# A change to a kernel

A Trainium2 kernel in raw Bass. Each change is traced through the code before it is run; then its result is given, and at the end why.

## The inputs

From the reference program:

~~~python
kernel_name = 'mk_flamingo_gated_d2_seqx_r8_1b9f37'
~~~

The reference program's inputs, by name, type and shape:

~~~text
x: float32 [16, 128, 256]
ctx_1024: float32 [16, 128, 128]
mask_BxS2_bf1: bool [16, 128]
g_xattn: float32 [2]
g_ffn: float32 [2]
L0_xattn_Wq: float32 [256, 2048]
L0_xattn_Wk: float32 [128, 2048]
L0_xattn_Wv: float32 [128, 2048]
L0_xattn_Wo: float32 [2048, 256]
L0_xattn_gq: float32 [128]
L0_xattn_gk: float32 [128]
L0_ffn_gate_W_packed: int32 [2048, 128]
L0_ffn_gate_scales: float32 [2048, 8]
L0_ffn_up_W_packed: int32 [2048, 128]
L0_ffn_up_scales: float32 [2048, 8]
L0_ffn_down_W_packed: int32 [256, 1024]
L0_ffn_down_scales: float32 [256, 64]
L1_xattn_Wq: float32 [256, 2048]
L1_xattn_Wk: float32 [128, 1024]
L1_xattn_Wv: float32 [128, 1024]
L1_xattn_Wo: float32 [2048, 256]
L1_ffn_W_router: float32 [8, 256]
L1_ffn_W_sgate: float32 [1, 256]
L1_ffn_Ws_gate_up: float32 [256, 1408]
L1_ffn_Ws_down: float32 [704, 256]
L1_ffn_We_gate_up: float32 [8, 256, 352]
L1_ffn_We_down: float32 [8, 176, 256]
~~~

## The kernel

This version passes the check below. Parts that the changes do not touch are left out, as marked.

~~~python
from contextlib import ExitStack
import concourse.bass as bass
from concourse import mybir
F32 = mybir.dt.float32
F32R = mybir.dt.float32r
I32 = mybir.dt.int32
U8 = mybir.dt.uint8
F8 = mybir.dt.float8e3
ALU = mybir.AluOpType
ACT = mybir.ActivationFunctionType
AX = mybir.AxisListType
P = 128
# ... lines 13 to 15 left out
H = 16
# ... lines 17 to 19 left out
QH = 4
NQ = H // QH
# ... lines 22 to 24 left out
I_SH, I_MOE, E = 704, 176, 8
# ... lines 26 to 59 left out
    def __init__(self, nc, core, name, tiles=None):
        self.nc, self.core = nc, core
# ... lines 62 to 100 left out
class EarlyWeights:
    def __init__(self, nc, core, offset, a):
        def at(name, shape, first):
            return nc.alloc_sbuf_tensor_at(name, shape, F32, offset=offset + 4 * first)
# ... lines 105 to 114 left out
def prepare_second(nc, core, Wq, w, a, early, norm):
    kv, rep = SKV, H // SKV
    nq_t, nk_t, nv_t = KD * H // 4, kv // 4, kv // 4
    with ExitStack() as ctx:
# ... lines 119 to 127 left out
        filled, hi_done, drained, split_done = (sem(n) for n in ("bank_filled", "hi_done", "transposes_drained", "split_done"))
# ... lines 129 to 139 left out
        with nc.Block() as block:
# ... lines 141 to 151 left out
            def _(pe):
                for n, (kind, i) in enumerate(units):
# ... lines 154 to 186 left out
                    last.then_inc(filled, 1)
# ... lines 188 to 194 left out
            def _(act):
                for n, (kind, i) in enumerate(units):
                    act.wait_ge(filled, n + 1)
# ... lines 198 to 219 left out
def quad_order(j):
    text = """
        K0 S1 Kc0 X0 EX0 Sm1 W0 R0 Kq0 K1 K2 W1 Rp0 K3 EX1 Kc1 Kq1 Kc2 Kr0 Kc3 X1 T0 R1 Th0 Kq2 S2 Kr1 Tl0 Kq3
        Q0 C0 Rp1 T1 Q1 Kr2 S3 Qv0 Kr3 Sm2 Ch0 KN0 QT0 Cl0 Th1 Qv1 KH0 Qq0 W2 EX2 Sm3 QTc0 Tl1 Q2 R2 Qr0 EX3 C1
        Rp2 Qq1 QT1 Qv2 Q3 Ch1 R3 Qr1 T2 QTc1 Cl1 Qv3 Qq2 Qr2 KT0 Th2 KH1 Tl2 CT0 KTc0 W3 KH2 KT1 Rp3 QT2 C2 Qq3
        KH3 LNA0 KTc1 E0 QTc2 Ch2 E1 T3 KT2 Th3 KTc2 KT3 KTc3 Qp0 Qp1 Qp2 Cl2 QT3 Tl3 QTc3 LNB0 C3 Qr3 Ch3
        CT1 Cl3 Qp3 CN0 S4 Sm4"""
    only = {"LNA": 2, "LNB": 2, "X": 3, "CT": 2, "CN": NQ - 1, "E": NQ}
    order = []
    for word in text.split():
        name, i = word.rstrip("01234"), int(word[-1])
        if only.get(name, j) == j:
            order.append((name, i % GB, j + i // GB))
    return order
def second_order():
    early = {(0, 0): "LA0", (0, 1): "LA1", (0, 2): "PL0", (0, 3): "E0 E1", (1, 0): "NA0", (1, 1): "NA1", (1, 2): "LB0", (1, 3): "LB1", (2, 0): "LB2",
             (2, 1): "LB3", (2, 2): "X0 X1", (3, 1): "CM0"}
    late = {(0, 0): "RQ1", (0, 1): "RK0 LA2 LA3", (0, 2): "PL1", (0, 3): "SC0", (1, 0): "LM0 SC1", (1, 1): "NA2 NA3 SC2", (1, 2): "NM0 SC3",
            (1, 3): "NB0 NB1", (2, 0): "NB2 NB3", (2, 1): "NX0 NX1", (2, 3): "RT0 RL0", (3, 1): "RS0", (3, 2): "RQ0", (3, 3): "CN0"}
    early_last = {(0, 2): "PL0", (0, 3): "E0 E1", (1, 0): "NA0", (1, 1): "NA3"}
    late_last = {(0, 0): "RQ1", (0, 1): "RK0", (0, 2): "PL1", (0, 3): "SC0", (1, 0): "NA1 NA2 SC1", (1, 1): "NM0 SC2", (1, 2): "NB0 NB1 SC3",
                 (1, 3): "NB2 NB3", (2, 0): "NX0 NX1", (2, 1): "RT0 RL0", (2, 2): "RS0", (2, 3): "RQ0"}
    final = """
        T0 Th0 Tl0 W0 EX1 S2 R1 Rp1 Sm2 C0 Ch0 Cl0 EA2 RQ1
        T1 Th1 Tl1 W1 EX2 S3 R2 Rp2 Sm3 SH0 C1 Ch1 Cl1 EA3 RK0
        T2 Th2 Tl2 PL0 W2 EX3 R3 Rp3 SH1 C2 Ch2 Cl2 SH2 XF0 WB0
        T3 Th3 Tl3 W3 SH3 WB1 C3 Ch3 Cl3 WB2 SH4 XF1 WB3 SH5 PL1 E0 E1"""
    order = []
    def heads(names, i, k):
        group, j = divmod(k + i // GB - 1, NQ)
        if k + i // GB < G * NQ:
            order.extend((group, name, i % GB, j + 1) for name in names.split())
    def project(i, k):
        group, j = divmod(k - 1, NQ)
        if k < G * NQ:
            order.extend((group, name, i, j) for name in ("Q", "Qc"))
    def beside(words, g, routed):
        for word in words.split():
            name, i = word[:-1], int(word[-1])
            if name in ROUTE:
                if routed >= 0:
                    order.append((routed + 1, name, i, NQ - 1))
            elif name in NEXT:
                if g + 1 < G:
                    order.append((g, name, i, NQ - 1))
            elif g:
                order.append((g - 1, name, i, NQ))
    beside("LB0 LB1 LB2 LB3 X0 X1", -1, -1)
    for i in range(GB):
        project(i, 0)
    heads("S Sm EA EX", 0, 0)
    heads("S Sm EA", 1, 0)
    beside("CM0 CN0", -1, -1)
    order.append((0, "SR", 0, NQ - 1))
    heads("R Rp", 0, 0)
    project(0, 1)
    project(1, 1)
    for k in range(G * NQ - 1):
        g, q = divmod(k, NQ)
        routed = g - 1 if q else g - 2
        for i in range(GB):
            ahead, behind = ((early_last, late_last) if g == G - 1 else (early, late))
            heads("T Th Tl", i, k)
            beside(ahead.get((q, i), ""), g, routed)
            if k:
                heads("W", i, k)
            heads("EX", i + 1, k)
            heads("S", i + 2, k)
            heads("R Rp", i + 1, k)
            heads("Sm", i + 2, k)
            heads("C Ch Cl", i, k)
            beside(" ".join(w for w in behind.get((q, i), "").split() if w[:-1] != "SC"), g, routed)
            beside(" ".join(w for w in behind.get((q, i), "").split() if w[:-1] == "SC"), g, g - 2)
            heads("EA", i + 2, k)
            project(*((i + 2, k + 1) if i < 2 else (i - 2, k + 2)))
    for word in final.split():
        name, i = word.rstrip("0123456789"), int(word[-1])
        if name in ROUTE:
            order.append((G - 1, name, i, NQ - 1))
        elif name in ("SH", "XF", "WB", "E"):
            order.append((G - 1, name, i, NQ))
        else:
            heads(name, i, G * NQ - 1)
    return order
# ... lines 304 to 312 stand in the diff
    pre = NQ - 1
# ... lines 314 to 327 stand in the diff
    return {"start": start, "first": first, "body": body, "last": last}
def with_weights(order, behind):
    out = []
    for name, i, j in order:
        out.append((name, i, j))
        for word in behind.get(f"{name}{i}", "").split():
            out.append((word[:-1], int(word[-1]), 0))
    return out
def attention(nc, core, block, layer, w, a, gate_up, norm, norm_after, packed, router):
    L = layer
    ctx_dram = a["ctx_1024"]
    with ExitStack() as ctx:
        def sb(name, shape, dt=F32):
            return ctx.enter_context(nc.sbuf_tensor(f"{name}_a{L}", shape, dt))
        def pair(name, shape):
            return [sb(f"{name}_{p}", shape, F32R) for p in ("hi", "lo")]
        sems = {}
        def sem(name):
            if name not in sems:
                sems[name] = core.sem(f"{name}_a{L}")
            return sems[name]
        q = sb("q", [P, 2, QH, N])
        probs = sb("probs", [P, 2, QH, P])
        pt = pair("pt", [P, QH * P])
        pc = pair("pc", [P, 2, GB, QH, P])
        xt = w["xt"] if L == 1 else pair("xt", [P, KD, N])
        cn = pair("cn", [P, GB, P])
        ctx_raw = sb("ctx_raw", [P, GB, P])
        xn = sb("xn", [P, GB, D])
        nmax = sb("nmax", [P, 2, QH])
        nbias = sb("nbias", [P, 2, QH])
        den = sb("den", [P, 2, QH])
        rden = sb("rden", [P, 2, QH])
        if L == 0:
            q_tok = sb("q_tok", [P, 2, QH * P])
            q_sq = sb("q_sq", [P, 2, QH * P])
            k_raw = sb("k_raw", [P, GB, QH * P])
            k_sq = sb("k_sq", [P, 2, QH * P])
            kt = sb("kt", [P, GB, QH * P])
            ct = pair("ct", [P, GB, P])
            small = sb("small", [P, 6])
            k_ss = sb("k_ss", [P, GB * QH])
            k_r = sb("k_r", [P, GB * QH])
            q_ss = sb("q_ss", [P, GB, QH])
            q_r = sb("q_r", [P, 2, GB, QH])
        else:
            cm = sb("cm", [P, GB, P])
            scores = probs
        out_bank = core.bank[0:2]
        proj_bank, s_bank, t_bank, c_bank = core.bank[2:4], core.bank[4:6], core.bank[6], core.bank[7]
        root = float(P) ** -0.5
        def out_of(b):
            return out_bank[b // 2][:, b % 2 * D:(b % 2 + 1) * D]
        def quads(g, j):
            return g * NQ + j
        def nth(per, m, i):
            return m * per + (i + 1)
        def round_of(name, g, j):
            if name in PROJ:
                return quads(g, j + 1)
            if name in NEXT:
                return g + 1
            if name in ROUTE:
                return max(g - 1, 0)
            if name == "E":
                return g
            if name in WEIGHTS:
                return 0
            return quads(g, j)
        per = {"X": 2, "CT": 2, "K": 4, "Q": 4, "KT": 4, "QT": 4, "NX": 2, "SR": 1, "RT": 1, "RK": 1, "XF": 2, "VT": 4, "VO": 8}
        filled = {n: sem(f"{n.lower()}_filled") for n in per if n not in ROUTE and n != "XF" and (L == 0 or n not in WEIGHTS)}
        released = {"X": sem("x_split"), "CT": sem("ct_split"), "K": sem("k_copied"), "KT": sem("kt_copied"),
                    "Q": sem("q_tok_copied" if L == 0 else "q_copied"), "QT": sem("q_copied")}
        if L == 0:
            released.update({"VT": sem("vt_copied"), "VO": sem("vo_split")})
            orders = orders_of()
            rings = {}
            for part, order in orders.items():
                ring = [s for s in order if s[0] in RING]
                shift = len(ring) % 2 if part == "start" else 0
                rings[part] = ring, {s: (n + shift) % 2 for n, s in enumerate(ring)}
            assert all(len(rings[part][0]) % 2 == 0 and rings[part][0][-2:] == rings["body"][0][-2:] for part in ("first", "body"))
# ... lines 410 to 414 left out
        def walk(emit):
            if L == 0:
                for s in orders["start"]:
                    emit("start", -1, *s)
                for s in orders["first"]:
                    emit("first", 0, *s)
# ... lines 421 to 428 left out
        def bank_of(part, g, name, i, j):
            fill = (DRAINED.get(name, name), i, j)
# ... lines 431 to 434 left out
        def _(sp):
# ... lines 436 to 439 left out
            if L == 0:
# ... lines 441 to 458 left out
                for t in range(2, NQ):
# ... lines 460 to 470 left out
            sp.wait_ge(filled["Q"], 4 * G * NQ)
# ... lines 472 to 476 left out
        def _(pe):
            def bank_free(part, g, step):
# ... lines 479 to 490 left out
                elif part == "first":
# ... lines 492 to 497 left out
            def step(part, g, name, i, j):
# ... lines 499 to 507 left out
                if name == "X":
# ... lines 509 to 512 left out
                elif name == "VT":
# ... lines 514 to 517 left out
                elif name == "VO":
# ... lines 519 to 523 left out
                elif name == "CT":
# ... lines 525 to 530 left out
                elif name == "K":
                    if i % 2 == 0:
                        pe.wait_ge(sem("ct_split"), nth(2, g + (j + 1) // NQ, i // 2))
                    t = (j + 1) % NQ
# ... lines 535 to 538 left out
                elif name == "Q":
                    if i == 0:
                        pe.wait_ge(sem("x_split"), nth(2, g + (j + 1) // NQ, 1))
                        if L == 0:
                            pe.wait_ge(sem("wq_split"), (j + 1) % NQ + 1)
                    h = (j + 1) % NQ * QH + i
                    cols = slice((j + 1) % NQ * QH * P, ((j + 1) % NQ + 1) * QH * P)
                    for k in range(KD if L == 0 else 0):
                        last = three_pass(nc, bank[:, :], [a[:, k, i * P:(i + 1) * P] for a in xt], [a[:, k, cols] for a in w["q"]],
                                          k == 0, k == KD - 1)
                    for k in range(KD if L == 1 else 0):
                        last = three_pass(nc, bank[:, :], [a[:, k, h * P:(h + 1) * P] for a in w["q"]], [a[:, k, :] for a in xt],
                                          k == 0, k == KD - 1)
                elif name == "KT":
                    pe.wait_ge(sem("kh_ready"), nth(4, m, i))
                    for h in range(QH):
                        last = nc.tensor.transpose(bank[:, h * P:(h + 1) * P], k_raw[:, i, h * P:(h + 1) * P], core.ident[:, :])
                elif name == "QT":
                    pe.wait_ge(sem("q_tok_copied"), nth(4, m, i))
                    for h in range(QH):
                        last = nc.tensor.transpose(bank[:, h * P:(h + 1) * P], q_tok[:, i % 2, h * P:(h + 1) * P], core.ident[:, :])
                elif name == "S":
                    if i == 0:
                        pe.wait_ge(sem("q_copied"), nth(4, quads(g, j), 3))
                        if L == 0:
                            pe.wait_ge(sem("kt_copied"), nth(4, quads(g, j), 3))
                    bank = s_bank[i % 2]
                    if L == 1:
                        batch = (g + j // NQ) * GB + i
                        keys = w["ctx_t"][:, bass.ds(batch * P, P)]
                    for h in range(QH):
                        last = nc.tensor.matmul(bank[:, h * P:(h + 1) * P], q[:, j % 2, h, i * P:(i + 1) * P],
                                                kt[:, i, h * P:(h + 1) * P] if L == 0 else keys, start=True, stop=True)
                    last.then_inc(sem("s_filled"), 1)
                    return
                elif name == "T":
                    pe.wait_ge(sem("probs_scaled"), nth(4, m, i))
                    for h in range(QH):
                        last = nc.tensor.transpose(t_bank[:, h * P:(h + 1) * P], probs[:, i % 2, h, :], core.ident[:, :])
                    last.then_inc(sem("t_filled"), 1)
                    return
                elif name == "C":
                    if i == 0 and j == NQ:
                        pe.wait_ge(sem("cn_ready"), g + 2)
                    pe.wait_ge(sem("pt_ready"), nth(4, m, i))
                    pe.wait_ge(sem("pc_ready"), m * 4 + i + credit("pc_ready"))
                    last = three_pass(nc, c_bank[:, :], [a[:, i, :] for a in cn], [a[:, :] for a in pt], True, True)
                    last.then_inc(sem("c_filled"), 1)
                    return
                elif name == "W":
                    if i == 0:
                        pe.wait_ge(sem("pc_ready"), nth(4, m - 1, GB - 1) + credit("pc_ready"))
                    if i == 0 and j == 1:
                        pe.wait_ge(sem("out_read"), 2 * g + credit("out_read"))
                    if L == 0 and i % 2 == 0:
                        pe.wait_ge(sem("vo_split"), (j - 1) * 2 + i // 2 + 1)
                    hh = (j - 1) * QH + i
                    for b in range(GB):
                        last = three_pass(nc, out_of(b), [a[:, (j - 1) % 2, b, i, :] for a in pc], [a[:, hh, :] for a in w["vo"]],
                                          hh == 0 and b % 2 == 0, hh == H - 1 and b % 2 == 1)
                    last.then_inc(sem("w_done"), 1)
                    return
                elif name == "WB":
                    pe.wait_ge(sem("pc_ready"), nth(4, m - 1, i) + credit("pc_ready"))
                    for h in range(QH):
                        last = three_pass(nc, out_of(i), [a[:, (j - 1) % 2, i, h, :] for a in pc], [a[:, H - QH + h, :] for a in w["vo"]],
                                          False, h == QH - 1 and i % 2 == 1)
                    last.then_inc(sem("w_done"), 1)
                    return
                else:
                    return
                last.then_inc(filled[name], 1)
            step.engine = pe
            walk(step)
        @block.scalar
        def _(act):
            def step(part, g, name, i, j):
                m = round_of(name, g, j)
                fill = DRAINED.get(name, name)
                bank = bank_of(part, g, name, i, j)
                if name in ROUTE:
                    router.scalar_step(act, name, m, i, bank)
                elif name == "XF":
                    gate_up.tokens_hi(act, 0, i, bank)
# ... lines 623 to 629 stand in the diff
                elif name == "CT":
                    nc.scalar.activation(flat(ct[0][:, 2 * i:2 * i + 2, :]), bank[:, 0:2 * P], ACT.Copy).then_inc(sem("ct_hi_ready"), 1)
                elif name == "WK":
                    act.wait_ge(sem(f"wk_loaded{i}"), 16)
                    cols = slice(i * QH * P, (i + 1) * QH * P)
                    nc.scalar.activation(w["k"][0][:, cols], w["k_raw"][:, cols], ACT.Copy).then_inc(sem("wk_hi"), 1)
                elif name == "WQ":
# ... lines 637 to 645 stand in the diff
                        nc.scalar.activation(core.gates[:, :], small[:, 0:4], ACT.Tanh).then_inc(sem("gates_made"), 1)
                elif name == "KTc":
                    if part == "start" and i == 0:
                        act.wait_ge(sem("gain_made"), 1)
                    nc.scalar.activation(kt[:, i, :], bank[:, :], ACT.Copy, scale=w["gain"][:, 0:1]).then_inc(sem("kt_copied"), 1)
                elif name == "Qq":
                    act.wait_ge(sem("q_tok_copied"), nth(4, m, i))
                    nc.scalar.activation(q_sq[:, i % 2, :], q_tok[:, i % 2, :], ACT.Square).then_inc(sem("q_squared"), 1)
                elif name == "QTc":
                    nc.scalar.activation(q[:, (j + 1) % 2, :, i * P:(i + 1) * P], bank[:, :].rearrange("p (h t) -> p h t", t=P),
                                         ACT.Copy).then_inc(sem("q_copied"), 1)
                elif name == "Qc":
                    nc.scalar.activation(q[:, (j + 1) % 2, i, :], bank[:, :], ACT.Copy).then_inc(sem("q_copied"), 1)
                elif name == "Kq":
                    act.wait_ge(sem("k_summed"), nth(4, m, i) - 2 + credit("k_summed"))
                    act.wait_ge(sem("k_copied"), nth(4, m, i))
                    nc.scalar.activation(k_sq[:, i % 2, :], k_raw[:, i, :], ACT.Square).then_inc(sem("k_squared"), 1)
                elif name in ("EX", "EA"):
                    act.wait_ge(sem("bias_ready"), nth(4, m, i))
                    for h in range(QH) if L == 0 else range(1) if name == "EA" else range(1, QH):
                        scale = q_r[:, j % 2, i, h:h + 1] if L == 0 else root
                        last = nc.scalar.activation(probs[:, i % 2, h, :], s_bank[i % 2][:, h * P:(h + 1) * P] if L == 0 else scores[:, i % 2, h, :], ACT.Exp,
                                                    bias=nbias[:, i % 2, h:h + 1], scale=scale, accum_out=den[:, i % 2, h:h + 1])
                    if name == "EX":
                        last.then_inc(sem("exp_done"), 1)
                elif name == "Th":
                    act.wait_ge(sem("t_filled"), nth(4, m, i))
                    nc.scalar.activation(pt[0][:, :], t_bank[:, :], ACT.Copy).then_inc(sem("pt_hi_ready"), 1)
                elif name == "Ch":
                    act.wait_ge(sem("c_filled"), nth(4, m, i))
                    nc.scalar.activation(flat(pc[0][:, j % 2, i, :, :]), c_bank[:, :], ACT.Copy).then_inc(sem("pc_hi_ready"), 1)
                elif name == "CN":
                    if L == 0:
                        act.wait_ge(sem("ctx_loaded"), m * 16 + 16)
                        src = ctx_raw
                    else:
                        act.wait_ge(sem("ctx_masked"), m + 1)
                        src = cm
                    nc.scalar.activation(flat(cn[0][:, :, :]), flat(src[:, :, :]), ACT.Copy).then_inc(sem("cn_hi_ready"), 1)
            step.engine = act
            walk(step)
        @block.vector
        def _(dve):
            def step(part, g, name, i, j):
                m = round_of(name, g, j)
                fill = DRAINED.get(name, name)
                bank = bank_of(part, g, name, i, j)
                if name in ROUTE:
                    router.vector_step(dve, name, m, i, bank)
                elif name == "XF":
                    gate_up.tokens_lo(dve, 0, i, bank)
                elif name == "SH":
                    gate_up.weights_lo(dve, i)
                elif name == "LNF":
                    norm_after.statistics(dve, 0)
                elif name == "LNA":
                    if L == 0:
                        dve.wait_ge(core.x_loaded[part != "start"], 16 if part == "start" else 16 * (G - 1))
                    norm.statistics(dve, m)
                elif name == "LNB":
                    norm.normalise(dve, m, xn, sem("xn_ready"))
                elif name == "LA":
                    norm.batch_statistics(m, i)
                elif name == "LM":
                    norm.moments(dve, m)
                elif name == "LB":
                    norm.normalise_batch(dve, m, i, xn, sem("xn_ready"))
                elif name == "X":
                    dve.wait_ge(sem("x_hi_ready"), nth(2, m, i))
                    nc.vector.tensor_tensor(xt[1][:, i, :], bank[:, :], f32(xt[0][:, i, :]), ALU.subtract).then_inc(sem("x_split"), 1)
                elif name == "CT":
                    dve.wait_ge(sem("ct_hi_ready"), nth(2, m, i))
                    hi, lo = (flat(c[:, 2 * i:2 * i + 2, :]) for c in ct)
                    nc.vector.tensor_tensor(lo, bank[:, 0:2 * P], f32(hi), ALU.subtract).then_inc(sem("ct_split"), 1)
                elif name == "WK":
                    dve.wait_ge(sem("wk_hi"), i + 1)
                    cols = slice(i * QH * P, (i + 1) * QH * P)
                    nc.vector.tensor_tensor(w["k"][1][:, cols], w["k_raw"][:, cols], f32(w["k"][0][:, cols]), ALU.subtract).then_inc(sem("wk_split"), 1)
                elif name == "WQ":
# ... lines 725 to 731 stand in the diff
                elif name == "Qv":
                    dve.wait_ge(filled["Q"], nth(4, m, i))
                    nc.vector.tensor_copy(q_tok[:, i % 2, :], bank[:, :]).then_inc(sem("q_tok_copied"), 1)
                elif name == "Kc":
                    dve.wait_ge(filled["K"], nth(4, m, i))
                    nc.vector.tensor_copy(k_raw[:, i, :], bank[:, :]).then_inc(sem("k_copied"), 1)
                elif name == "Kr":
                    dve.wait_ge(sem("k_squared"), nth(4, m, i))
                    nc.vector.tensor_reduce(k_ss[:, i * QH:(i + 1) * QH], k_sq[:, i % 2, :].rearrange("p (h d) -> p h d", d=P), AX.X,
                                            ALU.add).then_inc(sem("k_summed"), 1)
                elif name == "KN":
                    if part == "start":
                        dve.wait_ge(sem("gains_loaded"), 32)
                        nc.vector.scalar_tensor_tensor(out=w["gain"][:, :], in0=small[:, 4:5], scalar=float(P) ** 0.5, in1=small[:, 5:6],
                                                       op0=ALU.mult, op1=ALU.mult).then_inc(sem("gain_made"), 1)
                    dve.wait_ge(sem("k_summed"), nth(4, m, GB - 1) + credit("k_summed"))
                    nc.vector.tensor_scalar(k_ss[:, :], k_ss[:, :], P * EPS, None, ALU.add).then_inc(sem("k_ss_ready"), 1)
                elif name == "Qr":
                    dve.wait_ge(sem("q_squared"), nth(4, m, i))
                    nc.vector.tensor_reduce(q_ss[:, i, :], q_sq[:, i % 2, :].rearrange("p (h d) -> p h d", d=P), AX.X,
                                            ALU.add).then_inc(sem("q_summed"), 1)
                    dve.wait_ge(sem("q_summed"), nth(4, m, i))
                    nc.vector.tensor_scalar(q_ss[:, i, :], q_ss[:, i, :], P * EPS, None, ALU.add).then_inc(sem("q_ss_ready"), 1)
                elif name == "Sm":
                    dve.wait_ge(sem("s_filled"), nth(4, m, i))
                    if L == 0:
                        nc.vector.tensor_reduce(nmax[:, i % 2, :], s_bank[i % 2][:, :].rearrange("p (h s) -> p h s", s=P), AX.X, ALU.max,
                                                negate=True).then_inc(sem("max_ready"), 1)
                    else:
                        batch = (g + j // NQ) * GB + i
                        if m or i > 1:
                            dve.wait_ge(sem("exp_done"), nth(4, m, i) - 2)
                        for h in range(QH):
                            last = nc.vector.tensor_tensor_reduce(scores[:, i % 2, h, :], s_bank[i % 2][:, h * P:(h + 1) * P], w["bias"][:, batch * P:(batch + 1) * P],
                                                                  1.0, -3.0e38, ALU.add, ALU.max, nmax[:, i % 2, h:h + 1])
                        last.then_inc(sem("max_ready"), 1)
                    if L == 0 and i == 0:
                        dve.wait_ge(sem("q_norm_ready"), nth(4, m, QH - 1))
                    dve.wait_ge(sem("max_ready"), nth(4, m, i))
                    if L == 0:
                        last = nc.vector.tensor_tensor(nbias[:, i % 2, :], nmax[:, i % 2, :], q_r[:, j % 2, i, :], ALU.mult)
                    else:
                        last = nc.vector.tensor_scalar(nbias[:, i % 2, :], nmax[:, i % 2, :], -root, None, ALU.mult)
                    last.then_inc(sem("bias_ready"), 1)
                elif name == "R":
                    dve.wait_ge(sem("exp_done"), nth(4, m, i))
                    nc.vector.reciprocal(rden[:, i % 2, :], den[:, i % 2, :]).then_inc(sem("rden_ready"), 1)
                elif name == "Tl":
                    dve.wait_ge(sem("pt_hi_ready"), nth(4, m, i))
                    nc.vector.tensor_tensor(pt[1][:, :], t_bank[:, :], f32(pt[0][:, :]), ALU.subtract).then_inc(sem("pt_ready"), 1)
                elif name == "Cl":
                    dve.wait_ge(sem("pc_hi_ready"), nth(4, m, i))
                    hi, lo = (flat(c[:, j % 2, i, :, :]) for c in pc)
                    nc.vector.tensor_tensor(lo, c_bank[:, :], f32(hi), ALU.subtract).then_inc(sem("pc_ready"), 1)
                elif name == "CM":
                    dve.wait_ge(sem("ctx_loaded"), m * 16 + 16)
                    mask = w["mask_col"][:, bass.ds(m * GB, GB)].unsqueeze(2).to_broadcast([P, GB, P])
                    nc.vector.tensor_tensor(cm[:, :, :], ctx_raw[:, :, :], mask, ALU.mult).then_inc(sem("ctx_masked"), 1)
                elif name == "CN":
                    dve.wait_ge(sem("cn_hi_ready"), m + 1)
                    src = ctx_raw if L == 0 else cm
                    nc.vector.tensor_tensor(flat(cn[1][:, :, :]), flat(src[:, :, :]), f32(flat(cn[0][:, :, :])),
                                            ALU.subtract).then_inc(sem("cn_ready"), 1)
                elif name == "E":
                    dve.wait_ge(sem("w_done"), g * H + (H if L == 0 or g < G - 1 else H - QH + 2 * i + 2))
                    if L == 0:
                        dve.wait_ge(sem("gates_made"), 1)
                    here = flat(core.x[:, bass.ds(g * GB + 2 * i, 2), :])
                    nc.vector.scalar_tensor_tensor(out=here, in0=out_bank[i][:, :], scalar=core.gates[:, L:L + 1], in1=here,
                                                   op0=ALU.mult, op1=ALU.add).then_inc(sem("out_read"), 1)
            for first in ["pc_ready", "out_read"] + (["k_summed"] if L == 0 else []):
                dve.sem_inc(sem(first), credit(first))
            step.engine = dve
            walk(step)
        @block.gpsimd
        def _(pool):
            def step(part, g, name, i, j):
                m = round_of(name, g, j)
                if name in ROUTE:
                    router.gpsimd_step(pool, name, m, i, None)
                elif name == "LNF":
                    norm_after.root(pool, 0)
                elif name in ("LNA", "LM"):
                    norm.root(pool, m)
# ... lines 816 to 841 left out
        return {"weights_used": (sem("w_done"), G * H - QH + GB), "scores_read": (sem("max_ready"), 4 * G * NQ), "probs_read": (sem("pt_ready"), 4 * G * NQ),
                "context_read": (sem("pc_ready"), 4 * G * NQ + credit("pc_ready")), "sums_read": (sem("out_read"), 2 * G + credit("out_read"))}
def flamingo(nc, a, out):
    with ExitStack() as whole:
        core = Core(nc, whole)
# ... lines 847 to 893 left out
class PackedWeights:
    BLOCK = 32
    CODE_BITS = 0xB8 - 256 << 24
    W = 3 * P
# ... lines 898 to 921 left out
class SharedFront:
    def __init__(self, nc, core, router):
        self.nc, self.core, self.router = nc, core, router
# ... lines 925 to 936 left out
        self.filled, self.x_hi_ready, self.released = core.sem("x_filled_f1"), core.sem("x_hi_ready_f1"), core.sem("x_released_f1")
# ... lines 938 to 950 left out
    def transpose_tokens(self, m, k, bank):
        for b in range(GB):
            last = self.nc.tensor.transpose(bank[:, b * P:(b + 1) * P], self.router.pay[:, m * GB + b, k * P:(k + 1) * P], self.core.ident[:, :])
        last.then_inc(self.filled, 1)
    def tokens_hi(self, act, m, k, bank):
        act.wait_ge(self.filled, 2 * m + k + 1)
# ... lines 957 to 970 left out
def feed_forward(nc, core, early, norm, packed):
    NT = NF0 // P
    LAG = 2
    with ExitStack() as ctx:
# ... lines 975 to 991 left out
        codes = nc.alloc_sbuf_tensor_at("codes_dq", [P, 2, 2, packed.W], I32, offset=xt_space + late)
        value = nc.alloc_sbuf_tensor_at("value_dq", [P, 2, 2 * packed.W], F32, offset=xt_space + 4 * G * KD * N + late)
# ... lines 994 to 1000 left out
        ahead = {3: ["LNA 0"], 5: ["LNB 0"], 7: ["X 0", "X 1"]}
        late = {10: ["LNA 0"], 12: ["LNB 0"], 14: ["X 0", "X 1"]}
# ... lines 1003 to 1019 left out
        start = steps("SC 0", "CO 0", "VA 0", "LNB 0", "CO 1", "VA 1", "X 0", "X 1", "DG 0", "DD 0", "CO 2", "DG 1", "DD 1", "VA 2", "CO 3") + group_order(False, True)
        orders = {"start": start, "body": group_order(True, True), "last": group_order(True, False)}
        per = {"X": 2, "DG": NT, "DD": NT}
        filled = {n: sem(f"{n.lower()}_filled") for n in per}
        released = {n: sem(f"{n.lower()}_released") for n in filled}
        rings = {}
        for part, order in orders.items():
# ... lines 1027 to 1043 left out
        with nc.Block() as block:
# ... lines 1045 to 1049 left out
            def _(pe):
# ... lines 1051 to 1058 left out
                def step(part, g, name, i, groups):
# ... lines 1060 to 1062 left out
                    if name == "X":
# ... lines 1064 to 1067 left out
                    elif name == "GU":
                        if i == 0:
                            pe.wait_ge(released["X"], 2 * m + 2)
# ... lines 1071 to 1099 left out
                    last.then_inc(filled[name], 1)
# ... lines 1101 to 1103 left out
            def _(act):
# ... lines 1105 to 1107 left out
                def step(part, g, name, i, groups):
                    m = g + groups
                    bank = misc[rings[part][1][(name, i, groups)]] if name in per else None
                    if name == "X":
                        act.wait_ge(filled[name], nth(2, m, i))
                        nc.scalar.activation(xt_of(0, i, m), bank[:, :], ACT.Copy).then_inc(sem("x_hi_ready"), 1)
                    elif name == "DG":
                        act.wait_ge(filled["DG"], i + 1)
                        nc.scalar.activation(gu[0][:, :, :, i * P:(i + 1) * P], bank[:, :].rearrange("p (s k n) -> p s k n", s=2, k=KD),
                                             ACT.Copy).then_inc(sem("dg_hi_ready"), 1)
                    elif name == "DD":
                        act.wait_ge(filled["DD"], i + 1)
# ... lines 1120 to 1130 left out
            def _(dve):
# ... lines 1132 to 1135 left out
                def step(part, g, name, i, groups):
# ... lines 1137 to 1142 left out
                    elif name == "X":
                        dve.wait_ge(sem("x_hi_ready"), nth(2, m, i))
                        nc.vector.tensor_tensor(xt_of(1, i, m), bank[:, :], f32(xt_of(0, i, m)),
                                                ALU.subtract).then_inc(released["X"], 1)
# ... lines 1147 to 1189 left out
            def _(pool):
                def step(part, g, name, i, groups):
# ... lines 1192 to 1194 left out
                    elif name == "VA":
                        if i == 0:
                            pool.wait_ge(sem("scaled"), 1)
                        if i >= 2:
                            pool.wait_ge(filled["DD"], i - 1)
# ... lines 1200 to 1217 left out
class Router:
    def __init__(self, nc, core, a, offset):
        self.nc, self.core, self.a, self.end = nc, core, a, offset
# ... lines 1221 to 1231 left out
        self.before, self.ones = at("before", [P, P], F32R), at("ones", [P, P], F32R)
# ... lines 1233 to 1252 left out
        self.filled = {n: sem(f"{n.lower()}_filled") for n in ("SR", "NX", "RT", "RK")}
        self.released = {n: sem(f"{n.lower()}_released") for n in ("SR", "NX", "RT", "RK")}
# ... lines 1255 to 1261 left out
    def tensor_step(self, pe, name, m, i, bank):
# ... lines 1263 to 1272 left out
        elif name == "RT":
# ... lines 1274 to 1280 left out
        elif name == "RK":
# ... lines 1282 to 1292 left out
        last.then_inc(self.filled[name], 1)
    def scalar_step(self, act, name, m, i, bank):
        nc = self.nc
        if name == "SR":
            act.wait_ge(self.filled["SR"], 1)
            nc.scalar.activation(flat(self.weights[:, :, :]), bank[:, 0:KD * NF], ACT.Copy).then_inc(self.released["SR"], 1)
        elif name == "NX":
            act.wait_ge(self.filled["NX"], 2 * m + i + 1)
            if m and i == 0:
                act.wait_ge(self.filled["RT"], m)
            nc.scalar.activation(self.tokens[:, i, :], bank[:, :], ACT.Copy).then_inc(self.released["NX"], 1)
        elif name == "RL":
# ... lines 1305 to 1310 left out
    def vector_step(self, dve, name, m, i, bank):
# ... lines 1312 to 1321 left out
        elif name == "RL":
            dve.wait_ge(self.filled["RT"], m + 1)
            nc.vector.tensor_copy(logit[:, :, :], bank[:, 0:64].rearrange("p (b r) -> p b r", r=16)[:, :, 0:NF]).then_inc(self.released["RT"], 1)
            dve.wait_ge(self.released["RT"], m + 1)
            self.chained(dve, nc.vector.tensor_reduce(self.lmax[:, :], logit[:, :, 1:NF], AX.X, ALU.max))
# ... lines 1327 to 1329 left out
        elif name == "RS":
            dve.wait_ge(self.exp_ready, m + 1)
            nc.vector.tensor_reduce(sums[:, :, 0:1], expd[:, :, 1:NF], AX.X, ALU.add)
# ... lines 1333 to 1336 left out
        elif name == "RQ":
# ... lines 1338 to 1346 left out
            else:
                self.chained(dve, nc.vector.tensor_tensor(above[:, :, :, :], above[:, :, :, :], ties[:, :, :, :], ALU.add))
                self.chained(dve, nc.vector.tensor_reduce(rank[:, :, :], above[:, :, :, :], AX.X, ALU.add))
                if m:
                    dve.wait_ge(self.filled["RK"], m)
# ... lines 1352 to 1354 left out
        elif name == "PL" and i == 0:
            if m == 0:
                dve.wait_ge(self.counted, 6)
            dve.wait_ge(self.filled["RK"], m + 1)
            placed = bank[:, 0:GB * E].rearrange("p (b e) -> p b e", e=E)
            nc.vector.tensor_tensor(facts[:, 0, :, :], placed, self.base[:, m:m + 1, :].to_broadcast([P, GB, E]), ALU.add)
            nc.vector.tensor_tensor(self.base[:, m + 1, :], self.base[:, m, :], bank[:, 64:64 + E], ALU.add).then_inc(self.released["RK"], 1)
        elif name == "PL":
            dve.wait_ge(self.released["RK"], m + 1)
# ... lines 1364 to 1366 left out
            self.chained(dve, nc.vector.tensor_reduce(picked[:, :, :, :].rearrange("p r q b -> p (r q b)"),
                                                      prod[:, :, :, :].rearrange("p r q n -> p (r q n)").rearrange("p (x e) -> p x e", e=E), AX.X, ALU.add))
# ... lines 1369 to 1373 left out
    def gpsimd_step(self, pool, name, m, i, bank):
        nc, before, tri, base = self.nc, self.before, self.tri, self.base
        if name == "SR":
# ... lines 1377 to 1379 left out
            for tile, pattern, first, lanes in ((self.pay[:, :, D:D + 1], [[2 * P, B]], 0, 2), (self.facts[:, 2, :, :], [[0, GB], [1, E]], 0, 0),
                                                (base[:, 0, :], [[REGION, E]], 0, 0), (self.lane[:, :], [[0, 1]], 0, 1),
                                                (self.spill[:, :], [[P, 40]], 2 * B * P, 1), (self.number[:, :], [[1, 40]], 0, 0)):
                nc.gpsimd.iota(tile, pattern, base=first, channel_multiplier=lanes, allow_small_or_imprecise_dtypes=True).then_inc(self.counted, 1)
# ... lines 1384 to 1396 left out
def routed_feed_forward(nc, core, block, a, out_dram, gate_up, router, home, attended):
# ... lines 1398 to 1426 left out
    expert_f, first, local, expert_i, row_i = [at(n, router.scratch + 160 * k, [P, 40], t) for k, (n, t) in enumerate(
        (("expert_f", F32), ("first", F32), ("local", F32), ("expert_i", I32), ("row_i", I32)))]
# ... lines 1429 to 1447 left out
    extras = {
        0: ["NB 3 0", "NB 3 1", "NB 3 2", "NB 3 3", "SC 2 0", "SC 2 1", "SC 2 2", "SC 2 3"],
        1: ["X 1 0", "X 1 1", "SD 0", "SD 1", "SD 2"],
        2: ["NX 3 0", "NX 3 1", "SD 3", "SD 4", "SD 5"],
        3: ["RT 3", "SE 0", "SE 1", "RL 3"],
        4: ["RS 3", "RQ 3 0"],
        5: ["RQ 3 1"],
        6: ["RK 3", "SE 2", "SE 3"],
        7: ["PL 3 0", "PL 3 1", "SC 3 0", "SC 3 1", "SC 3 2", "SC 3 3", "SE 4"],
        8: ["TB 0"],
        9: ["X 2 0", "X 2 1", "SE 5"],
# ... lines 1459 to 1489 left out
    for j in range(TILES + 1):
# ... lines 1491 to 1495 left out
        order += steps(f"X {LAST} {j - 8}") if j in (8, 9) else []
# ... lines 1497 to 1500 left out
    filled = {"X": gate_up.filled, "XT": sem("xt_filled"), **router.filled}
    released = {"X": gate_up.released, "XT": sem("xt_released"), **router.released}
    ring = [s for s in order if s[0] in filled]
    def count(step):
        name, arg = step[0], step[1:]
        if name in ("X", "NX"):
# ... lines 1507 to 1510 left out
    def routing_bank(step):
        fill = {"RL": ("RT", *step[1:]), "PL": ("RK", step[1])}.get(step[0], step)
# ... lines 1513 to 1516 left out
    def _(sp):
# ... lines 1518 to 1531 left out
        for j in range(TILES):
# ... lines 1533 to 1537 left out
            if j >= 3:
                sp.wait_ge(filled["XT"], j - 2)
# ... lines 1540 to 1543 left out
        sp.wait_ge(filled["X"], 2 * G)
# ... lines 1545 to 1548 left out
        def store(first, batches):
            sp.dma_start(out_dram[first:first + batches].rearrange("b s d -> s b d"), core.x[:, first:first + batches, :]).then_inc(sem("stored"), 16)
# ... lines 1551 to 1558 left out
    def _(pe):
        def ring_bank(step):
# ... lines 1561 to 1564 left out
            else:
                pe.wait_ge(router.released["RK"], G - 1)
# ... lines 1567 to 1569 left out
        for step in order:
# ... lines 1571 to 1574 left out
            elif name == "X":
                gate_up.transpose_tokens(*arg, bank)
            elif name == "GU":
                s, = arg
                m, i = divmod(s, SLOTS)
                if i == 0:
                    pe.wait_ge(released["X"], 2 * m + 2)
# ... lines 1582 to 1617 left out
            elif name == "XT":
# ... lines 1619 to 1622 left out
                last.then_inc(filled["XT"], 1)
# ... lines 1624 to 1663 left out
    def _(act):
# ... lines 1665 to 1668 left out
        for step in order:
# ... lines 1670 to 1673 left out
            elif name == "X":
# ... lines 1675 to 1700 left out
            elif name == "XT":
                j, = arg
                act.wait_ge(filled["XT"], j + 1)
# ... lines 1704 to 1725 left out
    def _(dve):
# ... lines 1727 to 1733 left out
        def table():
# ... lines 1735 to 1744 left out
            chained(nc.vector.tensor_reduce(st, mine, AX.X, ALU.add))
# ... lines 1746 to 1748 left out
            chained(nc.vector.tensor_reduce(expert_f[:, :], over, AX.X, ALU.add))
            chained(nc.vector.tensor_tensor(over, over, nt.unsqueeze(1).to_broadcast([P, 40, E]), ALU.mult))
            chained(nc.vector.tensor_reduce(first[:, :], over, AX.X, ALU.add))
            chained(nc.vector.tensor_tensor(local[:, :], number[:, :], first[:, :], ALU.subtract))
# ... lines 1753 to 1755 left out
            chained(nc.vector.scalar_tensor_tensor(out=first[:, :], in0=expert_f[:, :], scalar=float(REGION), in1=goal[:, :], op0=ALU.mult, op1=ALU.add))
            nc.vector.tensor_copy(expert_i[:, :], expert_f[:, :])
            nc.vector.scalar_tensor_tensor(out=row_i[:, :], in0=local[:, :], scalar=float(P), in1=first[:, :], op0=ALU.mult,
                                           op1=ALU.add).then_inc(sem("table_ready"), 1)
        for step in order:
# ... lines 1761 to 1766 left out
            elif name == "X":
# ... lines 1768 to 1850 left out
    def _(pool):
        for step in order:
# ... lines 1853 to 1855 left out
            elif name == "TB":
                pool.wait_ge(router.filled["RT"], G)
# ... lines 1858 to 1890 left out
~~~

## The check

Each version is built for the chip and then run in the instruction-level simulator with its race detector on. The run must end, and the outputs must be finite and agree with the reference within bounds. A version can fail by a data race, a semaphore race, a deadlock, NaN or inf, wrong values, a read of memory that it has not written, or a refusal by the build. The simulator fills memory that was never written with NaN and refuses most reads of bytes that still belong to an earlier tile.

## Change 1, to the kernel above

~~~diff
--- before.py
+++ after.py
@@ -304,9 +304,9 @@
 ROUTE = ("SR", "NA", "NM", "NB", "NX", "RT", "RL", "RS", "RQ", "RK", "PL", "SC")
 NEXT = ("LNA", "LNB", "LA", "LM", "LB", "X", "CT", "CM", "CN")
 PROJ = ("K", "Kc", "Kq", "Kr", "KN", "KH", "KT", "KTc", "Q", "Qc", "Qv", "Qq", "Qr", "Qp", "QT", "QTc")
-WEIGHTS = ("WK", "WQ", "VT", "VO")
+WEIGHTS = ("WK", "WQ", "VT", "VTc", "VO", "VOc")
 RING = ("X", "CT", "K", "Q", "KT", "QT", "SR", "NX", "RT", "RK", "XF", "VT", "VO")
-DRAINED = {"Kc": "K", "Qc": "Q", "Qv": "Q", "KTc": "KT", "QTc": "QT", "RL": "RT", "PL": "RK"}
+DRAINED = {"Kc": "K", "Qc": "Q", "Qv": "Q", "KTc": "KT", "QTc": "QT", "RL": "RT", "PL": "RK", "VTc": "VT", "VOc": "VO"}
 def orders_of():
     def each(j, *names):
         return [(name, i, j) for i in range(4) for name in names]
@@ -314,14 +314,14 @@
     def listed(text):
         return [(word.rstrip("0123"), int(word[-1]), pre) for word in text.split()]
     start = listed("""
-        WK0 CT0 CT1 LNA0 K0 Kc0 K1 Kc1 Kq0 LNB0 Kr0 K2 Kc2 Kq1 Kr1 K3 Kc3 Kq2 Kr2 Kq3 Kr3 WQ0 X0 X1 KN0 KH0 KH1 KH2 KH3 VT0 VT1
-        Q0 Qv0 Q1 Qq0 QT0 QTc0 Qr0 Qp0 Qv1 VT2 Q2 Qq1 QT1 QTc1 Qr1 Qp1 Qv2 VT3 Q3 Qq2 QT2 QTc2 Qr2 Qp2 Qv3 WK1 Qq3 QT3 QTc3 Qr3 Qp3
+        WK0 CT0 CT1 LNA0 K0 Kc0 K1 Kc1 Kq0 LNB0 Kr0 K2 Kc2 Kq1 Kr1 K3 Kc3 Kq2 Kr2 WQ0 X0 X1 Kq3 Kr3 KN0 KH0 KH1 KH2 KH3 VT0 VTc0 VT1 VTc1
+        Q0 Qv0 Qq0 Q1 Qv1 Qq1 Qr0 Qp0 Q2 QT0 QTc0 Qv2 Qq2 Qr1 Qp1 Q3 QT1 QTc1 Qv3 Qq3 Qr2 Qp2 QT2 QTc2 WK1 Qr3 Qp3 QT3 QTc3
         KT0 KTc0 KT1 KTc1 KT2 KTc2 KT3 KTc3""")
-    start += [("S", 0, NQ), ("Sm", 0, NQ), ("CN", 0, pre)] + listed("WQ1")
-    start += with_weights([s for s in quad_order(NQ) if s[0] not in ("W", "E")], {"Kc3": "VO0", "KTc3": "VO1", "Rp2": "WK2", "Rp3": "WQ2"})
+    start += [("S", 0, NQ), ("Sm", 0, NQ), ("CN", 0, pre)] + listed("WQ1 VT2 VTc2 VT3 VTc3")
+    start += with_weights([s for s in quad_order(NQ) if s[0] not in ("W", "E")], {"Kc3": "VO0", "Tl0": "VOc0", "KTc3": "VO1", "QTc3": "VOc1", "Rp2": "WK2", "Rp3": "WQ2"})
     body = [s for j in range(1, NQ + 1) for s in quad_order(j)]
-    first = with_weights(quad_order(1), {"Kc3": "VO2", "KTc3": "VO3", "Rp2": "WK3", "Rp3": "WQ3"})
-    first += with_weights(quad_order(2), {"Kc3": "VO4", "KTc3": "VO5"}) + with_weights(quad_order(3), {"Kc3": "VO6", "KTc3": "VO7"}) + quad_order(NQ)
+    first = with_weights(quad_order(1), {"Kc3": "VO2", "Tl0": "VOc2", "KTc3": "VO3", "QTc3": "VOc3", "Rp2": "WK3", "Rp3": "WQ3"})
+    first += with_weights(quad_order(2), {"Kc3": "VO4", "Tl0": "VOc4", "KTc3": "VO5", "QTc3": "VOc5"}) + with_weights(quad_order(3), {"Kc3": "VO6", "Tl0": "VOc6", "KTc3": "VO7", "QTc3": "VOc7"}) + quad_order(NQ)
     last = [s for j in range(1, NQ) for s in quad_order(j)
             if s[0] not in NEXT and not (j == NQ - 1 and s[0] in PROJ) and s[2] < NQ]
     last += [("LNF", 0, NQ)] + each(NQ, "W") + [("E", 0, NQ), ("E", 1, NQ)]
@@ -623,7 +623,7 @@
                 elif name == "SH":
                     act.wait_ge(sem("s_filled"), 4 * G * NQ)
                     gate_up.weights_hi(act, i)
-                if name in ("X", "CT", "KTc", "Qc", "QTc", "VT", "VO"):
+                if name in ("X", "CT", "KTc", "Qc", "QTc", "VTc", "VOc"):
                     act.wait_ge(filled[fill], nth(per[fill], m, i))
                 if name == "X":
                     nc.scalar.activation(xt[0][:, i, :], bank[:, :], ACT.Copy).then_inc(sem("x_hi_ready"), 1)
@@ -637,9 +637,9 @@
                     act.wait_ge(sem(f"wq_loaded{i}"), 16)
                     cols = slice(i * QH * P, (i + 1) * QH * P)
                     nc.scalar.activation(w["q"][0][:, :, cols], w["q_raw"][:, :, cols], ACT.Copy).then_inc(sem("wq_hi"), 1)
-                elif name == "VT":
+                elif name == "VTc":
                     nc.scalar.activation(flat(w["v_t"][:, 4 * i:4 * i + 4, :]), bank[:, :], ACT.Copy).then_inc(sem("vt_copied"), 1)
-                elif name == "VO":
+                elif name == "VOc":
                     nc.scalar.activation(flat(w["vo"][0][:, 2 * i:2 * i + 2, :]), bank[:, :], ACT.Copy).then_inc(sem("vo_hi"), 1)
                     if i == 7:
                         act.wait_ge(sem("small_loaded"), 32)
@@ -725,7 +725,7 @@
                     dve.wait_ge(sem("wq_hi"), i + 1)
                     cols = slice(i * QH * P, (i + 1) * QH * P)
                     nc.vector.tensor_tensor(w["q"][1][:, :, cols], w["q_raw"][:, :, cols], f32(w["q"][0][:, :, cols]), ALU.subtract).then_inc(sem("wq_split"), 1)
-                elif name == "VO":
+                elif name == "VOc":
                     dve.wait_ge(sem("vo_hi"), i + 1)
                     hi, lo = (flat(v[:, 2 * i:2 * i + 2, :]) for v in w["vo"])
                     nc.vector.tensor_tensor(lo, bank[:, :], f32(hi), ALU.subtract).then_inc(sem("vo_split"), 1)
~~~

### Trace

1. The diff, hunk by hunk.
 - WEIGHTS gains VTc and VOc, and DRAINED maps them to VT and VO. RING is unchanged.
 - `start` is rewritten. Kq3/Kr3 come after WQ0 X0 X1. VT0/VT1 have separate drains. The Q/Qv/Qq/Qr/Qp/QT/QTc order changes, which touches `q_tok`, `q_sq`, `q` and the two `proj_bank` ring banks.
 - VT2/VT3 move behind WQ1. In `start` and `first`, VOc drains are placed after Tl0 and QTc3.
 - ScalarE: the filled wait and the drain branches are renamed to VTc and VOc.
 - VectorE: the `vo_split` branch is renamed to VOc.

2. Do the new names resolve? `listed("VTc0")` strips the digit and gives ("VTc", 0, 3), and its fill is ("VT", 0, 3), the same i and j. `with_weights` gives ("VOc", 0, 0) against ("VO", 0, 0). `round_of` returns 0 through WEIGHTS, and `per[fill]` is `per["VT"]`=4 or `per["VO"]`=8. Each VT and VO has exactly one drain in its own part: VO0/1 in `start`, and VO2/3, VO4/5, VO6/7 in quads 1, 2 and 3. The names hold together. The PE step still matches `"VT"` and `"VO"` only, so VTc and VOc fall to `else: return`.

3. Ring parity. `first` keeps six VO fills, so its length and last two entries are as before. `start` keeps its set of ring members, so `len(ring) % 2` does not change. The assertion about `first` and `body` still holds.

4. Can the late VO drains deadlock? Quad 3 around the fill reads K2 … K3 … Kc3 VO6 X1 T0 … Th0 … Tl0 VOc6 Kq3 Q0.
 - With two banks, VO6 needs K2 drained (Kc2 is earlier), X1 needs K3 drained (Kc3 is earlier), and Q0 needs VO6 drained (VOc6 is earlier).
 - Th0 and Tl0 need T0, which PE issues before Q0.
 - At the tail, the order is KT3 KTc3 VO QT3 Tl3 QTc3 VOc. QT3 needs KT3 drained. The next ring fill, CT1 or the next K0, comes after VOc.
 No cycle appears. The body of `bank_free` is left out, so this rests on the two-bank alternation.

5. The ring in `start` begins CT0 CT1 K0 K1 K2 K3 X0 X1 VT0 VT1 Q0 Q1 Q2 QT0 Q3 QT1 QT2 QT3 KT0..KT3 VT2 VT3. Each fill needs the one two before it drained: Q2 needs Qv0, QT0 needs Qv1, Q3 needs Qv2, QT1 needs QTc0, QT2 needs Qv3, QT3 needs QTc1, and KT0 needs QTc2. Each of these drains stands earlier in the list, so every engine can progress.

6. Kq3 waits `k_summed` at nth-2, which is 2 plus credit. Kr0 and Kr1 come earlier and supply that. Kr3 waits `k_squared` 4, and KN waits for all four sums. Moving Kq3/Kr3 behind X0 X1 is harmless. `k_sq[:, 1]` was read by Kr1 before Kq3 writes it, under that same wait.

7. `q_tok` has two slots, `q_tok[:, i % 2, :]`. Qv2 overwrites slot 0, which Qv0 wrote. Two readers must be finished: Qq0 on ScalarE and QT0 on TensorE.
 - Qq0: VectorE runs Qr0 before Qv2, and Qr0 has `dve.wait_ge(sem("q_squared"), nth(4, m, i))` with value 1. That closes the Qq0 side.
 - QT0: the only wait in the Qv branch is `dve.wait_ge(filled["Q"], nth(4, m, i))`, value 3 for i=2.

8. Does `filled["Q"]` = 3 imply that QT0 has finished? Formerly PE ran Q0 Q1 QT0 (VT2) Q2, so completion of Q2 covered QT0: the Trainium skill's TensorE page has matmuls starting and completing in program order. Now PE runs Q0 Q1 Q2 QT0 Q3 QT1. Q2 increments `filled["Q"]` to 3 before QT0's four transposes start. QT0 itself waits `q_tok_copied` ≥ 1, and its bank needs Qv1, so nothing holds it until after Qv2 or before it.

9. Could another VectorE wait close this? VectorE's printed stream there is Qv0, Qv1, Qr0, Qv2. Their waits are `filled["Q"]` 1 and 2, `q_squared` 1 and `q_summed` 1. None comes from QT0 or QTc0. QTc0 increments `q_copied` on ScalarE, but VectorE does not wait on it, and Qr0 needs only Qq0, which precedes QTc0 on ScalarE. Qp's code is left out; its input is the sum of squares, which depends on Qq0 only, and its position is before Q2 and QT0 in the list. A wait of Qp0 on QT0 would be a wait on a later step, and nothing printed suggests one.

10. By hand: Q2's last matmul completes. VectorE starts `tensor_copy(q_tok[:, 0, :], bank)`, 512 fp32 columns. At the same moment PE starts `transpose(bank[...], q_tok[:, 0, h * P:(h + 1) * P], ident)` for h=0..3. Both touch `q_tok[:, 0, 0:512]`, one writing and one reading, with no semaphore between them. On some schedules q for batch 0 would also take batch 2's columns.

11. The same shape one step on: Qv3 waits `filled["Q"]` 4, set by Q3, and PE issues QT1 after Q3. Slot 1 is read by QT1 and written by Qv3, again unordered. QT2 and QT3 have no later overwriter until the next quad. There, Q0 comes after them on PE and Qv0 waits for Q0, so those two are ordered.

12. `quad_order` for comparison: QT0 stands before Q2, and QT1 before Q3, so the steady quads keep the protection. The fault belongs to `start` only.

13. `q_sq`: Qq2 writes slot 0 after `q_tok_copied` 3, which comes from Qv2, behind Qr0 on the VectorE FIFO. Qq3 is covered by Qv3 behind Qr1. This side holds.

14. VT2/VT3 now run after S0, and their drains precede VO0 in the list. `vt_copied` reaches 4 before VO0 is drained. The exact wait of the VO fill is left out.

15. Weighing: names, parity and progress look sound, so no build refusal or deadlock is expected. The certain fault is the unordered pair Qv2 (write) and QT0 (read) on `q_tok` slot 0, repeated by Qv3 and QT1. It exists on every schedule as a missing order and is met early in the layer-0 prologue. A race detector would report it before any output comparison. The forecast is a data race.

Verdict before the run: it fails with a data race (chance of passing: 4 in 100).

### Result

The version failed with a data race.

~~~text
RaceCondition: Single-core race (core 0)
WRITE(q_tok_a0) without proper synchronization with prior op READ(q_tok_a0) which is PE instruction #51, but this WRITE is only synchronized with PE instructions through #50.
Prior Instruction I-176 :  PE Matmult wait:S[q_tok_copied_a0]>=1 out=[dt.float32@bank3_set:[[512, 128], [1, 128]]] in=[dt.float32@ident_set:[[128, 128], [1, 128]], dt.float32@q_tok_a0_set:[[1024, 128], [1, 128]]] start_tensor_calc=True stop_tensor_calc=True is_transpose=True tile_size=(128, 128) tile_position=(0, 0) 
Current Instruction I-3878 : DVE TensorCopy wait:S[q_filled_a0]>=3 out=[dt.float32@q_tok_a0_set:[[1024, 128], [1, 512]]] in=[dt.float32@bank2_set:[[512, 128], [1, 512]]]  update:S[q_tok_copied_a0]++1
~~~

## Trying a fix

Steps 7 to 9 and 11 found this fault. PE instruction #51, a `q_tok` transpose under `q_tok_copied_a0` >= 1, belongs to QT0, while the DVE TensorCopy with `q_filled_a0` >= 3 is Qv2, ordered only through PE #50. Qv2 must wait for QT0 and Qv3 for QT1; a `filled["QT"]` wait keeps the new order.

~~~diff
--- before.py
+++ after.py
@@ -732,4 +732,6 @@
                 elif name == "Qv":
                     dve.wait_ge(filled["Q"], nth(4, m, i))
+                    if i >= 2:
+                        dve.wait_ge(filled["QT"], nth(4, m, i) - 2)
                     nc.vector.tensor_copy(q_tok[:, i % 2, :], bank[:, :]).then_inc(sem("q_tok_copied"), 1)
                 elif name == "Kc":
~~~

In `start`, Qv2 waits for `filled["QT"]` 1 and Qv3 for 2, so both slot readers finish first. QT0 needs only Qv0 and the bank that Qv1 drained; QT1 needs QTc0, which precedes Qq2 on ScalarE, so no cycle forms. Uncounted QT increments follow the counted ones on PE. Steady quads already place QT0 and QT1 earlier. The remaining risk is a hidden fault in the left-out VT, VO, Qp or bank code, which looks smaller than the chance of a pass. Chance of passing: 80 in 100.

The patched version passed the check.

The run confirms the cure: Qv2 and Qv3 now follow QT0 and QT1, and the new order deadlocks nowhere in the simulator; the patched version was not run on a chip. In `start` it gives up the overlap of those copies with the transposes and keeps the whole change. In the steady quads the wait adds no order, since QT0 precedes Q2 and QT1 precedes Q3 there. No other place needs mending in the printed code.

## Why change 1 failed

The rule is that a slot may be rewritten only when the write is ordered after every read of its old contents, across engines by a wait that covers those reads, directly or through a later instruction; the message applies it. In the passing kernel `start` had QT0 before Q2 and QT1 before Q3, so the `filled["Q"]` wait was enough, since matmuls start and complete in program order (the Trainium skill's TensorE page). A chip would be exposed too: the skill's overview calls unsynchronised access by two engines a real hazard (not run).

The trace in hindsight. The forecast was right, by the true cause. Steps 7 to 9 decided it, and they hold.

The result confirms the Qv2 and QT0 pair. The second pair, Qv3 and QT1 of step 11, is not named by the message; the patched version has the wait for it, but no run tested that pair alone. That version's pass also bears out, for the simulator, the progress arguments of steps 4 and 5 and the VT and VO order of step 14. Steps 4, 9 and 14 leaned on the left-out `bank_free`, `Qp` and VO fill code.

To carry over. When a hand-written step order moves a fill ahead of a reader on the same engine, check every wait that used that fill's count to cover the reader, above all for double-buffered slots. Compare the prologue's order with the steady one pair by pair.
